# A change to a kernel

A Trainium2 kernel in raw Bass for eight cores. Each change is traced through the code before it is run; then its result is given, and at the end why.

## The inputs

From the reference program:

~~~python
kernel_name = 'mk_seq_postln_d1_jaxref_1024_1f0ce2'
~~~

The reference program's inputs, by name, type and shape, before any split over the cores:

~~~text
L0_attn_x: float32 [4, 4096, 1024]
L0_attn_W_in: float32 [1024, 1024]
L0_attn_b_in: float32 [1024]
L0_attn_B_mat: float32 [1024, 16]
L0_attn_C_mat: float32 [16, 1024]
L0_attn_W_B: float32 [1024, 1024]
L0_attn_b_B: float32 [1024]
L0_attn_W_D: float32 [1024, 1024]
L0_attn_b_D: float32 [1024]
L0_attn_W_out: float32 [1024, 1024]
L0_attn_b_out: float32 [1024]
L0_attn_W_ig: float32 [1024, 16]
L0_attn_b_ig: float32 [16]
L0_attn_W_fg: float32 [1024, 16]
L0_attn_b_fg: float32 [16]
L0_attn_gamma: float32 [1024]
L0_attn_beta: float32 [1024]
L0_ffn_w1: float32 [4096, 1024]
L0_ffn_conv_w: float32 [4096, 1, 3]
L0_ffn_conv_b: float32 [4096]
L0_ffn_w2: float32 [1024, 4096]
~~~

## The kernel

This version passes the check below. Parts that the changes do not touch are left out, as marked.

~~~python
import contextlib
import numpy as np
import ml_dtypes
import concourse.bass as bass
import concourse.mybir as mybir
from concourse.bass_utils import run_bass_kernel_spmd
F32 = mybir.dt.float32
BF16 = mybir.dt.bfloat16
I16 = mybir.dt.int16
F8 = mybir.dt.float8e4
AF = mybir.ActivationFunctionType
OP = mybir.AluOpType
AX = mybir.AxisListType.X
B, T, H, S, DH = 4, 4096, 1024, 16, 4096
EXT = T // 2 + 4
EXTP = 2176
EPS = 1e-5
NT = (EXT + 127) // 128
GM = 80
AW = 256
AWM = EXT - 7 * AW
NAG = 8
SW = 4 * AWM
RS = 5
NU = 32
NPRE = 8
GW = 256
NG = (T // 2) // GW
HW = GW + 2
NP = 16
RING = 48
MXP = 4
DQP = 10
QUANT_AT = {5: 0, 6: 1, 8: 2, 9: 3, 11: 4, 12: 5, 14: 6, 15: 7}
NSTEP = NP * (NG + 2) + 3
RQW = 384
def agroup(g):
    g0 = g * AW
    g1 = EXT if g == NAG - 1 else g0 + AW
    return g0, g1 - g0
def tile_group(t):
    g = min(t // 2, NAG - 1)
    return g, t - 2 * g
def tile_rows(t):
    return min(EXT, (t + 1) * 128) - t * 128
def group_tiles(g):
    return range(2 * g, 2 * g + 2) if g < NAG - 1 else range(2 * g, NT)
def tern_at(slot):
    k = slot - 16
# ... lines 50 to 71 stand in the diff
            s.append(tern_at(slot))
    return s
STREAM = build_stream()
# ... lines 75 to 91 stand in the diff
    def din(name, shape, dt=F32):
        return nc.dram_tensor(name, shape, dt, kind="ExternalInput").ap()
    x_tm = din("x_tm", [EXT, H])
    xo_fm = din("xo_fm", [NAG * 2 * 128, SW])
    xq_fm = din("xq_fm", [NPRE * 2 * 128, SW])
    W_in = din("W_in", [H, H])
    W_D = din("W_D", [H, H])
    W_out = din("W_out", [H, H])
# ... lines 100 to 115 left out
    qmask = din("qmask", [128, NT])
# ... lines 117 to 124 left out
    root = contextlib.ExitStack()
    st_b = contextlib.ExitStack()
    st_c = contextlib.ExitStack()
    def psum(stack, name, shape):
        return stack.enter_context(nc.psum_tensor(name, shape, F32))
# ... lines 130 to 134 left out
    off = (nc.sbuf_base + 31) // 32 * 32
    for reg, size in SIZES.items():
        start[reg] = fill[reg] = off
        off += size
# ... lines 139 to 148 left out
    dqcols = at("small", "dqcols", [128, NT])
# ... lines 150 to 155 left out
    s_qmask = at("small", "s_qmask", [128, NT])
    s_qm127 = at("small", "s_qm127", [128, NT])
# ... lines 158 to 161 left out
    tacc = at("small", "tacc", [128, 2 * NU])
# ... lines 163 to 172 left out
    for reg, n in (("win", "Win"), ("wdx", "WD"), ("wout", "Wout")):
        W_hi.append(at(reg, n + "_hi", [128, 8 * H], BF16))
        W_lo.append(at(reg, n + "_lo", [128, 8 * H], BF16))
    X_hi = [at("wdx", f"X_hi{i}", [128, 8 * AWM], BF16) for i in range(2)]
    X_lo = [at("wdx", f"X_lo{i}", [128, 8 * AWM], BF16) for i in range(2)]
# ... lines 178 to 180 left out
    pB_h = at("mid", "pB_h", [128, 8 * AWM], BF16)
    pB_l = at("mid", "pB_l", [128, 8 * AWM], BF16)
    yf = [at("mid", f"yf{i}", [128, AWM]) for i in range(2)]
    CA = at("mid", "CA", [81, H], BF16)
# ... lines 185 to 191 left out
    zS = [at("z", f"zS{i}", [128, 8 * AWM]) for i in range(2)]
# ... lines 193 to 199 left out
    ps_a = psum(st_b, "ps_a", [128, 2048])
    ps_tr = psum(st_b, "ps_tr", [128, 1024])
    ps_g = [psum(st_b, f"ps_g{i}", [128, 512]) for i in range(2)]
    st_b.close()
# ... lines 204 to 210 left out
    hpre = [at("stream", f"hpre{i}", [128, 2 * HW]) for i in range(2)]
# ... lines 212 to 215 left out
    hq_b = [at("mid", "hq_b0", [128, 32 * GW], BF16), at("z", "hq_b1", [128, 32 * GW], BF16)]
    hq_i = [at("mid", f"hq_i{i}", [128, 4 * GW], I16) for i in range(2)]
    dqs = [at("mid", f"dqs{i}", [128, HW]) for i in range(2)]
    o_t = [at("ladder", f"o_t{i}", [128, H]) for i in range(2)]
    sq_t = at("ladder", "sq_t", [128, H], BF16)
    ps_m1 = [psum(st_c, f"ps_m1_{i}", [128, 1024]) for i in range(2)]
    ps_o = psum(st_c, "ps_o", [128, 1024])
# ... lines 223 to 228 stand in the diff
    st_ld = [sem(f"st_ld{i}") for i in range(RS)]
    st_free = [sem(f"st_free{i}") for i in range(RS)]
    setup_v = sem("setup_v")
    ca_hi = sem("ca_hi")
    gt_mm = sem("gt_mm")
    gt_ev = sem("gt_ev")
    gt_tr = sem("gt_tr")
# ... lines 236 to 251 left out
    attn_mm = sem("attn_mm")
    xp_ev = sem("xp_ev")
    xp_hi = sem("xp_hi")
    xp_lo = sem("xp_lo")
    y_ev = sem("y_ev")
    y_hi = sem("y_hi")
    y_lo = sem("y_lo")
    z_ev = sem("z_ev")
# ... lines 260 to 273 left out
    dq_cp = sem("dq_cp")
# ... lines 275 to 279 left out
    h_ev = sem("h_ev")
# ... lines 281 to 301 left out
    def wait_loaded(eng, *item):
        i = PLACE[item]
        eng.wait_ge(st_ld[i % RS], 16 * (i // RS + 1))
    def wait_used(eng, *item):
        i = PLACE[item]
        eng.wait_ge(st_free[i % RS], i // RS + 1)
    def buf(*item):
        return stream[PLACE[item] % RS]
    def freed(*item):
        return st_free[PLACE[item] % RS]
# ... lines 312 to 325 stand in the diff
        eng.wait_ge(lad_g, LG * NT)
        eng.wait_ge(r1_st, 16 * NT)
        eng.wait_ge(r1q_st, 16 * (NT + 1))
    def x_index(kind, g, h):
        if kind == "xq":
            return 2 + 2 * g + h
        return h if g == 0 else 16 + 2 * g + h
# ... lines 333 to 338 left out
    def sp_tern_store(sp, w, i):
        k = (w - 1) * NU + i
# ... lines 341 to 354 left out
    def sp_stage_b(sp):
        lag = RS + 2
        for n in range(len(STREAM) + lag):
# ... lines 358 to 361 left out
            if n < len(STREAM):
# ... lines 363 to 365 left out
                if kind in ("xo", "xq"):
                    r0 = (2 * a + b) * 128
                    src = (xo_fm if kind == "xo" else xq_fm)[r0:r0 + 128, :]
# ... lines 369 to 378 left out
    def sp_group_r1q(sp, g):
        a0 = g * GW
        if g >= 2:
            sp.wait_ge(m1_mm, NP * (g - 1))
# ... lines 383 to 387 left out
    def sp_stage_c(sp):
        for i in range(4):
            sp.wait_ge(tb_st[i], 16 * NU // 4)
# ... lines 391 to 399 left out
        for i in range(4):
            sp.wait_ge(tb_st[i], 16 * 2 * NU // 4)
# ... lines 402 to 406 left out
        for L in range(1, NG + 2):
            g2 = L - 2
# ... lines 409 to 415 left out
            if L + 1 < NG:
                sp_group_r1q(sp, L + 1)
# ... lines 418 to 421 left out
        for i in range(2):
            sp.wait_ge(out_st[i], 16 * NG)
    def pe_fold_b(pe, c):
        wait_loaded(pe, "bt", 0, c)
        for nh in range(2):
            mm = pe.matmul(ps_tr[0:S, nh * 512:(nh + 1) * 512], bmt[:, c * S:(c + 1) * S],
                           buf("bt", 0, c)[:, nh * 512:(nh + 1) * 512],
                           start=(c == 0), stop=(c == 7))
        mm.then_inc(freed("bt", 0, c), 1)
    def pe_fold_rest(pe):
# ... lines 432 to 436 left out
        pe_chunk(pe, 5)
# ... lines 438 to 441 left out
        for c in range(8):
            mm = pe.matmul(ps_g[1][0:S, 1:2], bmt[:, c * S:(c + 1) * S], bbc[:, c:c + 1],
                           start=(c == 0), stop=(c == 7))
        mm.then_inc(bias_mm, 1)
        for c in range(8):
            wait_loaded(pe, "it", 0, c)
            for nh in range(2):
                mm = pe.matmul(ps_tr[0:GM, nh * 512:(nh + 1) * 512],
# ... lines 450 to 452 left out
            mm.then_inc(freed("it", 0, c), 1)
            if c in (2, 5):
                pe_chunk(pe, 6 + c // 3)
# ... lines 456 to 461 left out
    def pe_gates(pe, kind, g):
        n, bank, _ = gate_item(kind, g)
        slot = g % 2 if kind == "xo" else (g + 1) % 2
        w = agroup(g)[1] if kind == "xo" else AW
        o = ps_g[bank][0:GM, 0:w]
        if n == 0:
            pe.wait_ge(wg_lo, 1)
            pe.wait_ge(bias_v, 2)
        last = n - 2 if n <= NPRE else n - 1
        if last >= 0:
            pe.wait_ge(gate_sg, 2 * (last + 1))
            pe.wait_ge(gate_u, last + 1)
        for c in range(8):
            if c % 4 == 0:
                pe.wait_ge(x_hi, x_index(kind, g, c // 4) + 1)
                wait_used(pe, kind, g, c // 4)
            sh = WG_hi[:, c * GM:(c + 1) * GM]
            slo = WG_lo[:, c * GM:(c + 1) * GM]
            mh = X_hi[slot][:, c * AWM:c * AWM + w]
            ml = X_lo[slot][:, c * AWM:c * AWM + w]
            pe.matmul(o, sh, mh, start=(c == 0), stop=False)
            pe.matmul(o, slo, mh, start=False, stop=False)
            mm = pe.matmul(o, sh, ml, start=False, stop=(c == 7))
        mm.then_inc(gate_mm, 1)
    def pe_transposes(pe, t):
        g, si = tile_group(t)
        uw = tile_rows(t)
        pe.wait_ge(z_ev, 8 * (g + 1))
        if t >= 1:
            pe.wait_ge(lad_v, LV * (t - 1) + 4)
        for m in range(8):
            c0 = m * AWM + si * 128
            tr = pe.transpose(ps_tr[0:uw, m * 128:(m + 1) * 128],
# ... lines 495 to 506 stand in the diff
                if g == 0:
                    wait_used(pe, "w", ph, k)
                if ph == 0 and k % 4 == 0:
                    pe.wait_ge(x_hi, x_index("xo", g, k // 4) + 1)
                    wait_used(pe, "xo", g, k // 4)
                elif ph > 0:
                    pe.wait_ge((xp_lo, y_lo)[ph - 1], g * 8 + k + 1)
            mh = src_h[:, k * AWM:k * AWM + w]
            ml = src_l[:, k * AWM:k * AWM + w]
            pe.matmul(od, W_hi[ph][:, wc:wc + 128], mh, start=(k == 0), stop=False)
            pe.matmul(od, W_hi[ph][:, wc:wc + 128], ml, start=False, stop=False)
            mm = pe.matmul(od, W_lo[ph][:, wc:wc + 128], mh,
                           start=False, stop=(k == 7 and ph != 1))
        if ph == 1:
            if m == 0:
                pe.wait_ge(hs_lo, g + 1)
                pe.wait_ge(ca_hi, 4)
            mm = pe.matmul(od, CA[:, m * 128:(m + 1) * 128], hsA[g % 2][:, 0:w],
                           start=False, stop=True)
        mm.then_inc(attn_mm, 1)
    def pe_stage_b(pe):
        pe_chunk(pe, 0)
        pe.wait_ge(c_early, 16 * NEARLY)
        for c in range(8):
            pe_fold_b(pe, c)
            if c in (1, 3, 5):
                pe_chunk(pe, (c + 1) // 2)
        pe.nop().then_inc(gt_mm, 1)
        pe_chunk(pe, 4)
        pe.wait_ge(c_mid, 16 * NMID)
        pe_fold_rest(pe)
# ... lines 538 to 550 stand in the diff
                          ).then_inc(fin_mm, 1)
    def pe_m2(pe, g, j):
        si, r = divmod(j, 64)
        nh, c = divmod(r, 32)
        tn = 2 * g + si
        if j < 32 and c % 4 == 0:
            pe.wait_ge(q_cast, 8 * g + c // 4 + 1)
# ... lines 558 to 561 left out
        mm = pe.matmul(ps_o[:, nh * 512:(nh + 1) * 512],
                       hq_b[g % 2][:, c * GW + si * 128:c * GW + si * 128 + 128],
                       w2q[:, c * H + nh * 512:c * H + nh * 512 + 512],
                       start=(c == 0), stop=(c == 31))
        if c == 31:
            mm.then_inc(m2_mm, 1)
    def pe_m1(pe, L, p):
# ... lines 569 to 574 stand in the diff
            pe.wait_ge(w1_ld[p // 4], 16)
# ... lines 576 to 588 stand in the diff
            o = (t - 2 * g) * 128 + c0 - 1
            mm = pe.matmul(ps_t[:, o:o + c1 - c0],
                           dqcols[:, t:t + 1].to_broadcast([128, 128]), s_idf[:, c0:c1],
# ... lines 592 to 598 stand in the diff
        pe_dq(pe, 0)
# ... lines 600 to 607 stand in the diff
                for j in range(8 * p, 8 * p + 8):
                    pe_m2(pe, g2, j)
            if p == MXP + 1 and 0 <= q < NG:
                pe.wait_ge(mx_v, 3 * q + 2)
                if q >= 1:
                    pe.wait_ge(q_v, 8 * q)
                for si in range(2):
                    mm = pe.matmul(ps_s[:, si * 128:(si + 1) * 128],
                                   acol[q % 2][:, 4 + si:5 + si].to_broadcast([128, 128]),
                                   s_idf[:], start=True, stop=True)
# ... lines 618 to 625 stand in the diff
                for si in range(2):
                    tr = pe.transpose(ps_t[:, si * 128:(si + 1) * 128],
                                      rmax[:, si * 128:(si + 1) * 128], s_idf[:])
                tr.then_inc(mx_tr, 1)
    def dve_lo_stream(v, kind, g, h):
        slot = g % 2 if kind == "xo" else (g + 1) % 2
        s_ = slice(h * SW, (h + 1) * SW)
        v.wait_ge(x_hi, x_index(kind, g, h) + 1)
        v.tensor_sub(X_lo[slot][:, s_], buf(kind, g, h)[:], X_hi[slot][:, s_]
                     ).then_inc(freed(kind, g, h), 1)
    def dve_lo_weight(v, wi, c):
        s_ = slice(c * H, (c + 1) * H)
        v.wait_ge(w_hi, wi * 8 + c + 1)
        v.tensor_sub(W_lo[wi][:, s_], buf("w", wi, c)[:, 0:H], W_hi[wi][:, s_]
                     ).then_inc(freed("w", wi, c), 1)
    def dve_u(v, kind, g):
        n, bank, st = gate_item(kind, g)
        w = agroup(g)[1] if kind == "xo" else AW
        u = gs[st][64:80, AWM:AWM + w]
        v.wait_ge(gate_sg, 2 * n + 2)
        if kind == "xq" and g >= 2:
            v.wait_ge(scan_v, scan_index("xq", g - 2) + 1)
        if kind == "xo" and g >= 1:
            v.wait_ge(scan_v, scan_index("xo", g - 1) + 1)
        v.scalar_tensor_tensor(u, ps_g[bank][0:S, 0:w], bG[0:S, :], gs[st][32:48, 0:w],
                               OP.add, OP.mult).then_inc(gate_u, 1)
    def dve_scan(v, kind, g):
        n, bank, st = gate_item(kind, g)
        k = scan_index(kind, g)
        w = agroup(g)[1] if kind == "xo" else AW
        if kind == "xq" and g == 0:
            init = 0.0
        elif kind == "xo" and g == 0:
            init = hs0[:]
        else:
            pst = 1 + (g - 1) % 2 if kind == "xq" else gate_item("xo", g - 1)[2]
            pw = AW
            init = gs[pst][0:S, pw - 1:pw]
            v.wait_ge(scan_v, k)
        v.wait_ge(gate_u, n + 1)
        if kind == "xo" and g >= 2:
            v.wait_ge(hs_lo, g - 1)
        v.tensor_tensor_scan(gs[st][0:S, 0:w], gs[st][64:80, 0:w],
                             gs[st][64:80, AWM:AWM + w], init, OP.mult, OP.add
                             ).then_inc(scan_v, 1)
    def dve_hs_lo(v, g):
        w = agroup(g)[1]
        v.wait_ge(hs_hi, 2 * g + 2)
        v.tensor_sub(hsA[g % 2][32:48, 0:w], gs[g % 2][0:S, 0:w], hsA[g % 2][0:S, 0:w]
                     ).then_inc(hs_lo, 1)
    def dve_start(v):
# ... lines 677 to 681 left out
        for h in range(2):
            dve_lo_stream(v, "xo", 0, h)
# ... lines 684 to 697 left out
        for slot in range(5):
            dve_slot(v, slot)
# ... lines 700 to 702 left out
        dve_slot(v, 5)
# ... lines 704 to 707 left out
        for slot in (6, 7):
            dve_slot(v, slot)
# ... lines 710 to 714 left out
        for i in range(NPRE):
            dve_lo_stream(v, "xq", i, 0)
            if i == 0:
                dve_u(v, "xo", 0)
            else:
                dve_u(v, "xq", i - 1)
# ... lines 721 to 724 left out
                dve_scan(v, "xq", i - 1)
        dve_u(v, "xq", NPRE - 1)
        dve_scan(v, "xq", NPRE - 1)
# ... lines 728 to 733 left out
        dve_scan(v, "xo", 0)
        for c in range(8):
            if c == 4:
                dve_hs_lo(v, 0)
            dve_lo_weight(v, 1, c)
    def dve_tile(v, slot):
        t = tile_piece(slot, 1)
        if t is not None:
# ... lines 742 to 751 left out
        t = tile_piece(slot, 2)
        if t is not None:
# ... lines 754 to 759 left out
        t = tile_piece(slot, 3)
        if t is not None:
# ... lines 762 to 766 left out
        t = tile_piece(slot, 4)
        if t is not None:
# ... lines 769 to 776 left out
        t = tile_piece(slot, 7)
        if t is not None:
# ... lines 779 to 781 left out
        t = tile_piece(slot, 8)
        if t is not None:
# ... lines 784 to 786 left out
        t = tile_piece(slot, 9)
        if t is not None:
# ... lines 789 to 794 left out
    def dve_unit(v, slot):
        u = tern_at(slot - 1)
        if u and u[0] == "t2":
            k = (u[1] - 1) * NU + u[2]
            v.wait_ge(t2_sc, k + 1)
            if k >= 2:
                v.wait_ge(t2_cast, k - 1)
# ... lines 802 to 817 stand in the diff
            v.tensor_reduce(tsum[:], tacc[:].rearrange("p (c t) -> p c t", c=2), AX, OP.add
                            ).then_inc(fin_v, 1)
        if slot == FIN_SLOT + 1:
            v.wait_ge(fin_mm, 1)
            v.tensor_scalar(s_mean[:], ps_g[1][:, 0:2], 1.0 / (H * DH), 1e-5, OP.mult,
                            OP.max).then_inc(fin_v, 1)
            v.wait_ge(fin_v, 2)
# ... lines 825 to 835 stand in the diff
            if g >= 2 and m == 0:
                v.wait_ge(tr_pe, 2 * (g - 1))
            v.tensor_scalar(zS[g % 2][:, s_], od, s_binc[:, m:m + 1], None, OP.add
# ... lines 839 to 853 stand in the diff
            v.wait_ge(attn_mm, slot + 1)
# ... lines 855 to 866 stand in the diff
        for i in range(2):
            m = 2 * p + i
            k = 2 * n + i
            h = hpre[n % 2][:, i * HW:(i + 1) * HW]
            sa = sc_a[n % 2][:, i * GW:(i + 1) * GW]
            v.wait_ge(conv_a, k + 1)
            v.scalar_tensor_tensor(sa, h[:, 0:GW], s_cw[:, m:m + 1], sa, OP.mult, OP.add
                                   ).then_inc(conv_c, 1)
        for i in range(2):
            m = 2 * p + i
            k = 2 * n + i
            h = hpre[n % 2][:, i * HW:(i + 1) * HW]
# ... lines 879 to 882 left out
    def dve_evict(v, L, p):
        n = NP * L + p
        v.wait_ge(m1_mm, n + 1)
        if p == 0:
            v.wait_ge(dq_cp, L + 1)
        if n >= 2:
            v.wait_ge(conv_a, 2 * (n - 1))
# ... lines 890 to 896 stand in the diff
        ac = acol[q % 2]
        v.wait_ge(mx_tr, q + 1)
        v.tensor_reduce(ac[:, 0:2], ps_t[:, 0:GW].rearrange("p (c t) -> p c t", c=2),
                        AX, OP.max).then_inc(mx_v, 1)
        v.wait_ge(mx_v, 3 * q + 1)
        v.reciprocal(ac[:, 2:4], ac[:, 0:2]).then_inc(cw_v, 1)
        v.wait_ge(cw_v, 2 + q)
# ... lines 904 to 906 left out
    def dve_quant(v, q, j):
# ... lines 908 to 913 left out
        v.wait_ge(conv_s, NP * q + 2 * j + 2)
# ... lines 915 to 919 left out
    def dve_max(v, L, p):
        n = NP * L + p
        v.wait_ge(h_abs, n + 1)
        c = (NP + 1) * L + p
        if p == 0:
            if L >= 1:
# ... lines 926 to 932 left out
        if p == NP - 1:
            v.wait_ge(h_max, c + 1)
            if L >= 1:
                v.wait_ge(mx_tr, L)
            v.tensor_tensor(rmax[:], rmax2[:, 0:GW], rmax2[:, GW:2 * GW], op=OP.max
                            ).then_inc(h_max, 1)
    def dve_o_half(v, tn, nh):
        g, si = divmod(tn, 2)
        s_ = slice(nh * 512, (nh + 1) * 512)
        v.wait_ge(m2_mm, 2 * tn + nh + 1)
        if nh == 0:
            v.wait_ge(r1g_ld[tn % 2], 16 * (tn // 2 + 1))
            if tn >= 2:
                v.wait_ge(o_nrm, tn - 1)
        v.scalar_tensor_tensor(o_t[tn % 2][:, s_], ps_o[:, s_], acol[g % 2][:, 6 + si:7 + si],
                               o_t[tn % 2][:, s_], OP.mult, OP.add,
# ... lines 949 to 955 stand in the diff
        v.tensor_scalar(s_cw[:, 0:96], s_convw[:, 0:96], s_mean[:, 0:1], None, OP.mult
                        ).then_inc(cw_v, 1)
        v.wait_ge(cw_v, 1)
        for i in range(NSTEP):
            L, p = divmod(i, NP)
            q = L - 1
            if p == MXP + 1 and 0 <= q < NG:
# ... lines 963 to 968 stand in the diff
                dve_conv(v, i - 1)
            if 2 <= i <= NP * NG + 1:
                dve_max(v, *divmod(i - 2, NP))
            k = (i - 4) // 4 - 2 * NP // 4
# ... lines 973 to 979 stand in the diff
        wait_loaded(a, kind, g, h)
        if kind == "xq" and g == 1:
            a.wait_ge(attn_mm, 8)
            a.wait_ge(gate_mm, 1)
        elif kind == "xq" and g >= 2:
            a.wait_ge(gate_mm, gate_item("xq", g - 2)[0] + 1)
# ... lines 986 to 992 stand in the diff
        a.activation(W_hi[wi][:, c * H:(c + 1) * H], buf("w", wi, c)[:, 0:H], AF.Copy
                     ).then_inc(w_hi, 1)
    def act_gates(a, kind, g):
        n, bank, st = gate_item(kind, g)
        w = agroup(g)[1] if kind == "xo" else AW
        a.wait_ge(gate_mm, n + 1)
        if kind == "xq" and g >= 2:
            a.wait_ge(scan_v, scan_index("xq", g - 2) + 1)
        if kind == "xo" and g >= 1:
            a.wait_ge(scan_v, scan_index("xo", g - 1))
        for r in (slice(32, 48), slice(64, 80)):
            a.activation(gs[st][r, 0:w], ps_g[bank][r, 0:w], AF.Sigmoid, bias=bG[r, :]
                         ).then_inc(gate_sg, 1)
    def act_hs_hi(a, g):
# ... lines 1007 to 1013 stand in the diff
    def act_xtm_load(a, t):
        if t >= 1:
            a.wait_ge(lad_v, LV * (t - 1) + 5)
        else:
            a.wait_ge(ca_hi, 4)
        e = tile_rows(t)
        a.dma_start(out=xtm[0:e, :], in_=x_tm[t * 128:t * 128 + e, :]).then_inc(xtm_ld, 16)
    def act_start(a):
        for dst, src in ((s_binc, b_in_cols), (bmt, B_cols), (wigt, ig_cols), (wfgt, fg_cols)):
            a.dma_start(out=dst[:], in_=src[:]).then_inc(c_early, 16)
        act_hi_stream(a, "xo", 0, 0)
        act_hi_stream(a, "xo", 0, 1)
# ... lines 1026 to 1028 left out
        a.activation(CA[0:32, :], xtm[0:32, :], AF.Copy).then_inc(ca_hi, 1)
        a.activation(CA[32:64, :], xtm[32:64, :], AF.Copy).then_inc(ca_hi, 1)
        a.activation(t_s[64:81, :].bitcast(BF16)[:, 0:H], xtm[64:81, :], AF.Copy
                     ).then_inc(ca_hi, 1)
        for slot in range(4):
# ... lines 1034 to 1037 left out
        a.activation(t_s[0:S, :], ps_tr[0:S, :], AF.Copy).then_inc(gt_ev, 1)
        for slot in range(4, 8):
# ... lines 1040 to 1042 left out
        a.activation(t_s[0:GM, :], ps_tr[0:GM, :], AF.Copy).then_inc(wgt_ev, 1)
        a.wait_ge(wgt_tr, 1)
        a.activation(WG_hi[:].rearrange("p (c t) -> p c t", c=2),
                     ps_tr[:].rearrange("p (c t) -> p c t", c=2)[:, :, 0:4 * GM], AF.Copy
                     ).then_inc(wg_hi, 1)
        for i in range(NPRE):
            act_hi_stream(a, "xq", i, 0)
            act_hi_stream(a, "xq", i, 1)
            if i == 0:
                act_gates(a, "xo", 0)
            else:
                act_gates(a, "xq", i - 1)
        act_gates(a, "xq", NPRE - 1)
        for c in range(8):
            if c == 4:
                act_hs_hi(a, 0)
            act_hi_weight(a, 1, c)
    def act_tile(a, slot):
        t = tile_piece(slot, 4)
        if t is not None and t + 1 < NT:
            act_xtm_load(a, t + 1)
        t = tile_piece(slot, 6)
        if t is not None:
            e = tile_rows(t)
            a.wait_ge(lad_g, LG * t + 6)
            if t >= 1:
                a.wait_ge(r1_st, 16 * t)
            a.activation(ab[0:e, :], t_s[0:e, :], AF.Abs, bias=lc[0:e, 4:5]
                         ).then_inc(lad_a, 1)
        t = tile_piece(slot, 8)
        if t is not None:
            e = tile_rows(t)
            a.wait_ge(lad_v, LV * t + 9)
            a.wait_ge(lad_g, LG * t + 7)
            a.activation(ab[0:e, :], t_s[0:e, :], AF.Identity, bias=lc[0:e, 5:6],
                         scale=lc[0:e, 3:4]).then_inc(lad_a, 1)
            a.wait_ge(lad_a, LA * t + 2)
            a.dma_start(out=r1_hbm[t * 128:t * 128 + e, :], in_=ab[0:e, :]
                        ).then_inc(r1_st, 16)
        t = tile_piece(slot, 10)
        if t is not None:
            e = tile_rows(t)
            a.wait_ge(lad_v, LV * t + 11)
            a.wait_ge(r1q_st, 16 * (t + 1))
            a.activation(q_b[0:e, :], q_i[0:e, :], AF.Copy).then_inc(lad_a, 1)
            a.wait_ge(lad_a, LA * (t + 1))
# ... lines 1089 to 1103 stand in the diff
        if u:
            k = (u[1] - 1) * NU + u[2]
            wait_loaded(a, *u)
            d = buf(*u)[:, 0:1024]
            if u[0] == "t1":
                a.activation(d, d, AF.Abs, accum_out=tacc[:, k:k + 1]).then_inc(freed(*u), 1)
            else:
                if k == 0:
                    a.wait_ge(fin_v, 3)
                a.activation(d, d, AF.Identity, scale=trec[:, u[1] - 1:u[1]]
# ... lines 1114 to 1127 stand in the diff
            if c >= 2:
# ... lines 1129 to 1142 stand in the diff
        a.wait_ge(h_ev, n + 1)
        if n >= 2:
            a.wait_ge(conv_s, n - 1)
        for i in range(2):
            m = 2 * p + i
            a.activation(sc_a[n % 2][:, i * GW:(i + 1) * GW],
                         hpre[n % 2][:, i * HW + 1:i * HW + 1 + GW], AF.Identity,
                         bias=s_convb[:, m:m + 1], scale=s_cw[:, 32 + m:33 + m]
                         ).then_inc(conv_a, 1)
# ... lines 1152 to 1157 stand in the diff
        a.activation(hact[:, c0:c0 + 2 * GW], sc_a[n % 2][:], AF.Silu).then_inc(conv_s, 1)
        a.wait_ge(conv_s, n + 1)
        if n >= 2:
            a.wait_ge(h_max, (NP + 1) * ((n - 2) // NP) + (n - 2) % NP + 1)
        a.activation(habs[n % 2][:], hact[:, c0:c0 + 2 * GW], AF.Abs).then_inc(h_abs, 1)
    def act_cast(a, q, j):
        J = 8 * q + j
# ... lines 1165 to 1167 left out
        a.activation(hq_b[q % 2][:, j * 1024:(j + 1) * 1024], hq_i[J % 2][:], AF.Copy
# ... lines 1169 to 1176 left out
        a.wait_ge(o_col, OC * (tn + 1))
        a.activation(o_t[tn % 2][:], o_t[tn % 2][:], AF.Identity, bias=tcl[tn % 2][:, 9:10],
                     scale=tcl[tn % 2][:, 8:9]).then_inc(o_nrm, 1)
    def act_dq(a, g):
        a.wait_ge(dq_mm, g + 1)
        if g >= 2:
            a.wait_ge(h_ev, NP * (g - 1))
# ... lines 1184 to 1197 stand in the diff
                act_silu(a, i - 1)
            if p in QUANT_AT and 0 <= q < NG:
                act_cast(a, q, QUANT_AT[p])
            tn = (i - 9) // 8 - 2 * NP // 8
            if i % 8 == 1 and 0 <= tn < 2 * NG:
                act_o_square(a, tn)
# ... lines 1204 to 1213 stand in the diff
        slot = g % 2 if kind == "xo" else (g + 1) % 2
        s_ = slice(h * SW, (h + 1) * SW)
        gp.wait_ge(x_hi, x_index(kind, g, h) + 1)
        gp.tensor_sub(X_lo[slot][:, s_], buf(kind, g, h)[:], X_hi[slot][:, s_]
                      ).then_inc(freed(kind, g, h), 1)
    def pool_tile(gp, slot):
        t = tile_piece(slot, 0)
        if t is not None:
# ... lines 1222 to 1225 left out
        t = tile_piece(slot, 2)
        if t is not None:
# ... lines 1228 to 1234 left out
        t = tile_piece(slot, 5)
        if t is not None:
# ... lines 1237 to 1248 left out
        t = tile_piece(slot, 7)
        if t is not None:
# ... lines 1251 to 1260 left out
        t = tile_piece(slot, 8)
        if t is not None:
            e, b = tile_rows(t), LG * t
            gp.wait_ge(lad_v, LV * t + 10)
            gp.tensor_tensor(lc[0:e, 10:11], lc[0:e, 9:10], lc[0:e, 3:4], op=OP.mult
                             ).then_inc(lad_g, 1)
            gp.wait_ge(lad_g, b + 11)
            gp.tensor_tensor(lc[0:e, 11:12], lc[0:e, 10:11], s_qm127[0:e, t:t + 1],
                             op=OP.mult).then_inc(lad_g, 1)
    def pool_stage_b(gp):
        for i in range(NPRE):
# ... lines 1272 to 1278 stand in the diff
                k = (u[1] - 1) * NU + u[2]
                wait_used(gp, *u)
                if k >= 4:
                    gp.wait_ge(tb_st[k % 4], 16 * (k // 4))
# ... lines 1283 to 1288 stand in the diff
            if tn >= 2:
                gp.wait_ge(o_nrm, tn - 1)
            gp.tensor_tensor(c[:, 3:4], c[:, 0:1], c[:, 1:2], op=OP.add).then_inc(o_col, 1)
            gp.wait_ge(o_col, b + 1)
            gp.tensor_scalar(c[:, 4:5], c[:, 3:4], -1.0 / H, None, OP.mult
                             ).then_inc(o_col, 1)
            gp.wait_ge(o_col, b + 2)
# ... lines 1296 to 1328 left out
    root.close()
# ... lines 1330 to 1335 left out
def make_in_maps(inputs):
# ... lines 1337 to 1394 left out
    for c in range(8):
        b, half = c // 2, c % 2
        s = half * 2048
        lo, hi = s - 2, s + 2048 + 2
        xe = np.zeros((EXT, H), f32)
        a, bb = max(0, lo), min(T, hi)
        xe[a - lo:bb - lo] = x[b, a:bb]
        qm = np.zeros((EXTP,), f32)
        qm[a - lo:bb - lo] = 1.0
        m = dict(shared)
        m["x_tm"] = xe
        m["xo_fm"] = halves(np.stack([xe[g * AW:g * AW + AWM] for g in range(NAG)]))
# ... lines 1407 to 1411 left out
        m["qmask"] = np.ascontiguousarray(qm.reshape(NT, 128).T)
        m["hsel"] = np.full((GM, 1), float(half), f32)
        in_maps.append(m)
# ... lines 1415 to 1424 left out
~~~

## The check

Each version is built for the chip and then run in the instruction-level simulator with its race detector on. The run must end, and the outputs must be finite and agree with the reference within bounds. A version can fail by a data race, a semaphore race, a deadlock, NaN or inf, wrong values, a read of memory that it has not written, or a refusal by the build. The simulator fills memory that was never written with NaN and refuses most reads of bytes that still belong to an earlier tile. The race detector takes semaphore waits and drains, with what follows from them, as order. Queue order serves between TensorE's matmuls and transposes, except in the row-tile case below; on another engine it does not order a compute instruction's write after an earlier compute instruction's read, whatever the distance. It also counts as data races, when nothing orders them, two engines on one PSUM bank and 32-partition quadrant, reads included; two matmuls from different row tiles of one tiling mode into one bank and quadrant; and two Pool instructions in which different Q7 cores both read or both write the same 16 partitions, the cores being counted from each operand's start partition. A wait on an engine's compute instruction covers its earlier compute instructions. Most reads of SBUF or PSUM bytes last written under another tensor's name are refused, padding included.

## Change 1, to the kernel above

~~~diff
--- before.py
+++ after.py
@@ -50,22 +50,38 @@
     if 0 <= k < 2 * NU:
         return "t1", 1 + k // NU, k % NU
     p, m = divmod(slot - T2_SLOT, 8)
-    k = 6 * p + m - 1
-    if p >= 0 and 1 <= m <= 6 and k < 2 * NU:
+    k = 7 * p + m - 3
+    if p >= 0 and m < 7 and 0 <= k < 2 * NU:
         return "t2", 1 + k // NU, k % NU
     return None
-T2_SLOT = 24 + 2 * NU
+T2_SLOT = 16 + 2 * NU
 FIN_SLOT = 16 + 2 * NU
+NSLOT = 24 * NAG
+TAIL = 24 * (NAG - 2)
+FS = NSLOT - 16
+def slot_chunk(slot):
+    if slot < TAIL:
+        return slot // 24, slot // 8 % 3, slot % 8
+    k = (slot - TAIL) // 8
+    return NAG - 2 + k % 2, k // 2, slot % 8
+def phase_end(g, ph):
+    if g < NAG - 2:
+        return 24 * g + 8 * (ph + 1)
+    return TAIL + 16 * ph + 8 * (g - NAG + 2) + 8
+XO_AT, GATE_AT = {}, {}
+for _g in range(1, NAG):
+    _x, _t = (24 * _g - 14, 24 * _g - 4) if _g < NAG - 1 else (TAIL + 1, TAIL + 12)
+    XO_AT[_x], XO_AT[_x + 2] = (_g, 0), (_g, 1)
+    GATE_AT[_t] = _g
 def build_stream():
     s = [("xo", 0, 0), ("xo", 0, 1)]
     s += [("w", 0, c) for c in range(8)]
     s += [("bt", 0, c) for c in range(8)] + [("it", 0, c) for c in range(8)]
     s += [("xq", i, h) for i in range(NPRE) for h in range(2)]
     s += [("w", 1, c) for c in range(8)]
-    for slot in range(8, 24 * NAG):
-        g, r = divmod(slot, 24)
-        if r in (10, 12) and g + 1 < NAG:
-            s.append(("xo", g + 1, (r - 10) // 2))
+    for slot in range(8, NSLOT):
+        if slot in XO_AT:
+            s.append(("xo",) + XO_AT[slot])
         if slot < 16:
             s.append(("w", 2, slot - 8))
         if tern_at(slot):
@@ -75,17 +91,13 @@
 PLACE = {item: i for i, item in enumerate(STREAM)}
 def unit_block(w, i):
     return ((i // 4) * 128, (i % 4) * 1024) if w == 1 else (i * 128, 0)
-TILE_SLOTS = {0: 0, 9: 1}
-def tile_piece(slot, off):
-    g, r = divmod(slot, 24)
-    if g < NAG:
-        for first, si in TILE_SLOTS.items():
-            if r - off == first and g >= 1:
-                return 2 * (g - 1) + si
-        return None
-    v = slot - 24 * NAG - off
-    return 2 * (NAG - 1) + v // 9 if v >= 0 and v % 9 == 0 and v // 9 < 3 else None
-NSLOT = 24 * NAG
+TILE_AT = {24 * (g + 1) + 9 * i: 2 * g + i for g in range(NAG - 2) for i in range(2)}
+TILE_AT.update({NSLOT - 8 + 9 * i: 2 * (NAG - 2) + i for i in range(NT - 2 * (NAG - 2))})
+def tile_piece(place, off):
+    return TILE_AT.get(place - off)
+def step_places(i):
+    return (FS + i,) if i < 8 else (FS + 2 * i - 8, FS + 2 * i - 7)
+LADDER_STEPS = 2 * NP
 LADDER_STEPS = 30
 def build_nc():
     nc = bass.Bass("TRN2", target_bir_lowering=False)
@@ -223,6 +235,10 @@
     ps_t = psum(st_c, "ps_t", [128, 512])
     ps_s = psum(st_c, "ps_s", [128, 512])
     st_c.close()
+    st_d = contextlib.ExitStack()
+    ps_below = psum(st_d, "ps_below", [128, 3072])
+    ps_ts = psum(st_d, "ps_ts", [128, 1024])
+    st_d.close()
     c_early = sem("c_early")
     c_mid = sem("c_mid")
     c_late = sem("c_late")
@@ -312,14 +328,23 @@
     def wait_slot(eng, n):
         if n < 4:
             return
-        g, r = divmod(n - 4, 24)
-        ph, m = divmod(r, 8)
+        g, ph, m = slot_chunk(n - 4 if n < FS + 4 else n - 2)
         eng.wait_ge((xp_ev, y_ev, z_ev)[ph], g * 8 + m + 1)
+    def attn_bank(slot):
+        return slot % 4 if slot < FS else slot % 2
+    def xp_bufs(g):
+        return (X_hi[0], X_lo[0]) if g == NAG - 1 else (pB_h, pB_l)
+    def y_bufs(g):
+        if g < NAG - 2:
+            return X_hi[g % 2], X_lo[g % 2]
+        return (X_hi[1], X_lo[1]) if g == NAG - 2 else (pB_h, pB_l)
+    def m1_bank(n):
+        return ps_ts if n < NP and n % 2 == 0 else ps_m1[n % 2]
     def wait_stream_done(eng):
         for item in STREAM[-RS:]:
             wait_used(eng, *item)
     def wait_attention(eng, ph):
-        eng.wait_ge(attn_mm, 24 * (NAG - 1) + 8 * (ph + 1))
+        eng.wait_ge(attn_mm, phase_end(NAG - 1, ph))
     def wait_ladder(eng):
         eng.wait_ge(lad_v, LV * NT)
         eng.wait_ge(lad_a, LA * NT)
@@ -495,12 +520,12 @@
                               zS[g % 2][:, c0:c0 + uw], s_idf[:])
         tr.then_inc(tr_pe, 1)
     def pe_chunk(pe, slot):
-        g, r = divmod(slot, 24)
-        ph, m = divmod(r, 8)
+        g, ph, m = slot_chunk(slot)
         g0, w = agroup(g)
-        od = ps_a[:, (slot % 4) * 512:(slot % 4) * 512 + w]
+        b = attn_bank(slot)
+        od = ps_a[:, b * 512:b * 512 + w]
         wait_slot(pe, slot)
-        src_h, src_l = (pB_h, pB_l) if ph == 1 else (X_hi[g % 2], X_lo[g % 2])
+        src_h, src_l = ((X_hi[g % 2], X_lo[g % 2]), xp_bufs(g), y_bufs(g))[ph]
         for k in range(8):
             wc = k * H + m * 128
             if m == 0:
@@ -538,13 +563,12 @@
         pe_gates(pe, "xo", 0)
         for i in range(NPRE):
             pe_gates(pe, "xq", i)
-        for slot in range(8, NSLOT):
+        for slot in range(8, FS):
             pe_chunk(pe, slot)
             if tile_piece(slot, 0) is not None:
                 pe_transposes(pe, tile_piece(slot, 0))
-            g, r = divmod(slot, 24)
-            if r == 20 and g + 1 < NAG:
-                pe_gates(pe, "xo", g + 1)
+            if slot in GATE_AT:
+                pe_gates(pe, "xo", GATE_AT[slot])
             if slot == FIN_SLOT:
                 pe.wait_ge(fin_v, 1)
                 pe.matmul(ps_g[1][:, 0:2], s_ones[:], tsum[:], start=True, stop=True
@@ -569,6 +593,12 @@
         n = NP * L + p
         if n >= 2:
             pe.wait_ge(h_ev, n - 1)
+        if n == 0:
+            pe.wait_ge(dq_cp, 1)
+        if n == 1:
+            pe.wait_ge(y_ev, 8 * NAG)
+        if n == NP:
+            pe.wait_ge(z_ev, 8 * NAG)
         if p == 0:
             pe.wait_ge(r1t_ld[L % 2], 128 * (L // 2 + 1))
         if L == 0 and p % 4 == 0:
@@ -576,13 +606,15 @@
         for i in range(2):
             m = 2 * p + i
             for c in range(8):
-                mm = pe.matmul(ps_m1[n % 2][:, i * 512:i * 512 + HW],
+                mm = pe.matmul(m1_bank(n)[:, i * 512:i * 512 + HW],
                                w1q[:, c * DH + m * 128:c * DH + m * 128 + 128],
                                r1qg[L % 2][:, c * RQW + 1:c * RQW + 1 + HW],
                                start=(c == 0), stop=(c == 7))
         mm.then_inc(m1_mm, 1)
     def pe_dq(pe, g):
         pe.wait_ge(lad_g, LG * (2 * g + 3))
+        if g == 1:
+            pe.wait_ge(h_ev, NP)
         if g >= 2:
             pe.wait_ge(mx_v, 3 * (g - 2) + 1)
         for t, c0, c1 in ((2 * g, 1, 128), (2 * g + 1, 0, 128), (2 * g + 2, 0, 3)):
@@ -592,7 +624,6 @@
                            start=True, stop=True)
         mm.then_inc(dq_mm, 1)
     def pe_stage_c(pe):
-        pe.wait_ge(z_ev, 8 * NAG)
         pe.wait_ge(gate_sg, 2 * (NPRE + NAG))
         pe.wait_ge(gate_u, NPRE + NAG)
         pe.wait_ge(fin_v, 2)
@@ -600,8 +631,12 @@
         for i in range(NP * (NG + 2)):
             L, p = divmod(i, NP)
             q, g2 = L - 1, L - 2
-            if tile_piece(NSLOT + i, 0) is not None:
-                pe_transposes(pe, tile_piece(NSLOT + i, 0))
+            if i < NP:
+                pe_chunk(pe, FS + i)
+            if i < LADDER_STEPS:
+                for place in step_places(i):
+                    if tile_piece(place, 0) is not None:
+                        pe_transposes(pe, tile_piece(place, 0))
             if i == 2 * NP:
                 pe.wait_ge(lad_v, LV * NT)
             if g2 >= 0:
@@ -618,8 +653,8 @@
                 mm.then_inc(s2_bc, 1)
             if L < NG:
                 pe_m1(pe, L, p)
-            if p == DQP and L + 1 < NG:
-                pe_dq(pe, L + 1)
+            if i == NP or L >= 1 and p == DQP and L + 1 < NG:
+                pe_dq(pe, 1 if i == NP else L + 1)
             if p == MXP and 0 <= q < NG:
                 pe.wait_ge(h_max, (NP + 1) * (q + 1))
                 pe.wait_ge(dq_cp, min(L, NG - 1) + 1)
@@ -802,16 +837,15 @@
             v.tensor_scalar(tk[k % 2][:], buf(*u)[:, 0:1024], 1.49, -1.49, OP.min, OP.max
                             ).then_inc(freed(*u), 1)
     def dve_beside(v, slot):
-        g, r = divmod(slot, 24)
-        if r in (11, 13) and g + 1 < NAG:
-            dve_lo_stream(v, "xo", g + 1, (r - 11) // 2)
+        if slot - 1 in XO_AT:
+            dve_lo_stream(v, "xo", *XO_AT[slot - 1])
         if 8 <= slot < 16:
             dve_lo_weight(v, 2, slot - 8)
-        if r == 22 and g + 1 < NAG:
-            dve_u(v, "xo", g + 1)
-            dve_scan(v, "xo", g + 1)
-        if r == 0 and 1 <= g < NAG:
-            dve_hs_lo(v, g)
+        if slot - 2 in GATE_AT:
+            dve_u(v, "xo", GATE_AT[slot - 2])
+            dve_scan(v, "xo", GATE_AT[slot - 2])
+        if slot - 4 in GATE_AT:
+            dve_hs_lo(v, GATE_AT[slot - 4])
         if slot == FIN_SLOT:
             for i in range(2 * NU - RS, 2 * NU):
                 wait_used(v, "t1", 1 + i // NU, i % NU)
@@ -825,11 +859,11 @@
             v.reciprocal(trec[:], s_mean[:]).then_inc(fin_v, 1)
         dve_tile(v, slot)
     def dve_slot(v, slot):
-        g, r = divmod(slot, 24)
-        ph, m = divmod(r, 8)
+        g, ph, m = slot_chunk(slot)
         g0, w = agroup(g)
         s_ = slice(m * AWM, m * AWM + w)
-        od = ps_a[:, (slot % 4) * 512:(slot % 4) * 512 + w]
+        b = attn_bank(slot)
+        od = ps_a[:, b * 512:b * 512 + w]
         c = g * 8 + m
         if ph == 0:
             v.wait_ge(attn_mm, slot + 1)
@@ -839,15 +873,16 @@
                             ).then_inc(xp_ev, 1)
             dve_unit(v, slot)
             v.wait_ge(xp_hi, c + 1)
-            v.tensor_sub(pB_l[:, s_], zS[g % 2][:, s_], pB_h[:, s_]).then_inc(xp_lo, 1)
+            hi, lo = xp_bufs(g)
+            v.tensor_sub(lo[:, s_], zS[g % 2][:, s_], hi[:, s_]).then_inc(xp_lo, 1)
             dve_beside(v, slot)
         elif ph == 1:
             dve_unit(v, slot)
             if m < 7:
                 dve_beside(v, slot)
             v.wait_ge(y_hi, c + 1)
-            v.tensor_sub(X_lo[g % 2][:, s_], yf[m % 2][:, 0:w], X_hi[g % 2][:, s_]
-                         ).then_inc(y_lo, 1)
+            hi, lo = y_bufs(g)
+            v.tensor_sub(lo[:, s_], yf[m % 2][:, 0:w], hi[:, s_]).then_inc(y_lo, 1)
             if m == 7:
                 dve_beside(v, slot)
         else:
@@ -855,12 +890,13 @@
             v.wait_ge(xp_ev, 8 * (g + 1))
             v.scalar_tensor_tensor(zS[g % 2][:, s_], od, s_boutc[:, m:m + 1],
                                    zS[g % 2][:, s_], OP.add, OP.add).then_inc(z_ev, 1)
-            dve_unit(v, slot)
-            dve_beside(v, slot)
+            if slot < FS:
+                dve_unit(v, slot)
+                dve_beside(v, slot)
     def dve_stage_b(v):
         dve_start(v)
         v.wait_ge(c_late, 16 * NLATE)
-        for slot in range(8, NSLOT):
+        for slot in range(8, FS):
             dve_slot(v, slot)
     def dve_conv(v, n):
         p = n % NP
@@ -890,7 +926,7 @@
             v.wait_ge(conv_d, 2 * (n - 1))
         v.scalar_tensor_tensor(
             hpre[n % 2][:].rearrange("p (c t) -> p c t", c=2),
-            ps_m1[n % 2][:].rearrange("p (c t) -> p c t", c=2)[:, :, 0:HW], 1.0,
+            m1_bank(n)[:].rearrange("p (c t) -> p c t", c=2)[:, :, 0:HW], 1.0,
             dqs[L % 2][:, None, :].to_broadcast([128, 2, HW]),
             OP.mult, OP.mult).then_inc(h_ev, 1)
     def dve_mx(v, q):
@@ -949,7 +985,7 @@
                                accum_out=tcl[tn % 2][:, nh:nh + 1]).then_inc(o_ev, 1)
     def dve_stage_c(v):
         wait_stream_done(v)
-        wait_attention(v, 2)
+        wait_attention(v, 1)
         v.wait_ge(t2_cast, 2 * NU)
         for i in range(4):
             v.wait_ge(tb_st[i], 16 * 2 * NU // 4)
@@ -963,6 +999,8 @@
                 dve_mx(v, q)
             if p in QUANT_AT and 0 <= q < NG:
                 dve_quant(v, q, QUANT_AT[p])
+            if i < NP:
+                dve_slot(v, FS + i)
             if i < NP * NG:
                 dve_evict(v, L, p)
             if 1 <= i <= NP * NG:
@@ -973,7 +1011,8 @@
             if i % 4 == 0 and 0 <= k < 4 * NG:
                 dve_o_half(v, k // 2, k % 2)
             if i < LADDER_STEPS:
-                dve_tile(v, NSLOT + i)
+                for place in step_places(i):
+                    dve_tile(v, place)
     def act_hi_stream(a, kind, g, h):
         slot = g % 2 if kind == "xo" else (g + 1) % 2
         s_ = slice(h * SW, (h + 1) * SW)
@@ -986,7 +1025,7 @@
         elif kind == "xo" and g == 1:
             a.wait_ge(gate_mm, gate_item("xq", 6)[0] + 1)
         elif kind == "xo" and g >= 2:
-            a.wait_ge(attn_mm, 24 * (g - 1))
+            a.wait_ge(attn_mm, phase_end(g - 2, 2))
         a.activation(X_hi[slot][:, s_], buf(kind, g, h)[:], AF.Copy).then_inc(x_hi, 1)
     def act_hi_weight(a, wi, c):
         wait_loaded(a, "w", wi, c)
@@ -1007,7 +1046,7 @@
         w = agroup(g)[1]
         a.wait_ge(scan_v, scan_index("xo", g) + 1)
         if g >= 2:
-            a.wait_ge(attn_mm, 24 * (g - 2) + 16)
+            a.wait_ge(attn_mm, phase_end(g - 2, 1))
         for r in (0, 64):
             a.activation(hsA[g % 2][r:r + S, 0:w], gs[g % 2][0:S, 0:w], AF.Copy
                          ).then_inc(hs_hi, 1)
@@ -1089,15 +1128,14 @@
             a.dma_start(out=r1q_hbm[t * 128:t * 128 + e, :], in_=q_b[0:e, :]
                         ).then_inc(r1q_st, 16)
     def act_beside(a, slot):
-        g, r = divmod(slot, 24)
-        if r in (10, 12) and g + 1 < NAG:
-            act_hi_stream(a, "xo", g + 1, (r - 10) // 2)
+        if slot in XO_AT:
+            act_hi_stream(a, "xo", *XO_AT[slot])
         if 8 <= slot < 16:
             act_hi_weight(a, 2, slot - 8)
-        if r == 21 and g + 1 < NAG:
-            act_gates(a, "xo", g + 1)
-        if r == 23 and g + 1 < NAG:
-            act_hs_hi(a, g + 1)
+        if slot - 1 in GATE_AT:
+            act_gates(a, "xo", GATE_AT[slot - 1])
+        if slot - 3 in GATE_AT:
+            act_hs_hi(a, GATE_AT[slot - 3])
         if slot == 20:
             act_xtm_load(a, 0)
         u = tern_at(slot)
@@ -1114,14 +1152,13 @@
                              ).then_inc(t2_sc, 1)
         act_tile(a, slot)
     def act_slot(a, slot):
-        g, r = divmod(slot, 24)
-        ph, m = divmod(r, 8)
+        g, ph, m = slot_chunk(slot)
         g0, w = agroup(g)
         s_ = slice(m * AWM, m * AWM + w)
         c = g * 8 + m
         if ph == 0:
             a.wait_ge(xp_ev, c + 1)
-            a.activation(pB_h[:, s_], zS[g % 2][:, s_], AF.Copy).then_inc(xp_hi, 1)
+            a.activation(xp_bufs(g)[0][:, s_], zS[g % 2][:, s_], AF.Copy).then_inc(xp_hi, 1)
         elif ph == 1:
             od = ps_a[:, (slot % 4) * 512:(slot % 4) * 512 + w]
             a.wait_ge(attn_mm, slot + 1)
@@ -1129,14 +1166,14 @@
                 a.wait_ge(y_lo, c - 1)
             a.activation(yf[m % 2][:, 0:w], od, AF.Tanh).then_inc(y_ev, 1)
             a.wait_ge(y_ev, c + 1)
-            a.activation(X_hi[g % 2][:, s_], yf[m % 2][:, 0:w], AF.Copy).then_inc(y_hi, 1)
+            a.activation(y_bufs(g)[0][:, s_], yf[m % 2][:, 0:w], AF.Copy).then_inc(y_hi, 1)
         act_beside(a, slot)
     def act_stage_b(a):
         act_start(a)
         a.wait_ge(pad_v, 1)
         a.dma_start(out=r1q_hbm[EXT:EXTP, :], in_=q_b[0:EXTP - EXT, :]
                     ).then_inc(r1q_st, 16)
-        for slot in range(8, NSLOT):
+        for slot in range(8, FS):
             act_slot(a, slot)
     def act_tap(a, n):
         p = n % NP
@@ -1152,6 +1189,8 @@
     def act_silu(a, n):
         c0 = (n % (RING // 2)) * 2 * GW
         a.wait_ge(conv_d, 2 * n + 2)
+        if n == NP:
+            wait_attention(a, 2)
         if n >= RING // 2:
             a.wait_ge(q_v, (n - RING // 2) // 2 + 1)
             a.wait_ge(h_abs, n - RING // 2 + 1)
@@ -1184,14 +1223,14 @@
         a.activation(dqs[g % 2][:], ps_t[:, 0:HW], AF.Copy).then_inc(dq_cp, 1)
     def act_stage_c(a):
         wait_stream_done(a)
-        wait_attention(a, 2)
+        wait_attention(a, 1)
         a.wait_ge(t2_cast, 2 * NU)
         a.wait_ge(cw_v, 1)
         for i in range(NSTEP):
             L, p = divmod(i, NP)
             q = L - 1
-            if i == 0:
-                act_dq(a, 0)
+            if i in (0, NP):
+                act_dq(a, i // NP)
             if i < NP * NG:
                 act_tap(a, i)
             if 1 <= i <= NP * NG:
@@ -1204,10 +1243,11 @@
             tn = (i - 10) // 8 - 2 * NP // 8
             if i % 8 == 2 and 0 <= tn < 2 * NG:
                 act_o_norm(a, tn)
-            if p == DQP + 1 and L + 1 < NG:
+            if L >= 1 and p == DQP + 1 and L + 1 < NG:
                 act_dq(a, L + 1)
             if i < LADDER_STEPS:
-                act_tile(a, NSLOT + i)
+                for place in step_places(i):
+                    act_tile(a, place)
             if i == LADDER_STEPS:
                 wait_ladder(a)
     def pool_lo_stream(gp, kind, g, h):
@@ -1272,7 +1312,7 @@
             pool_lo_stream(gp, "xq", i, 1)
         gp.wait_ge(setup_v, 5)
         gp.wait_ge(c_late, 16 * NLATE)
-        for slot in range(8, NSLOT + LADDER_STEPS):
+        for slot in range(8, FS):
             pool_tile(gp, slot)
             u = tern_at(slot - 1)
             if u and u[0] == "t2":
@@ -1283,6 +1323,9 @@
                 gp.tensor_copy(tb[k % 4][:], tk[k % 2][:], saturate=False
                                ).then_inc(t2_cast, 1)
     def pool_stage_c(gp):
+        for i in range(LADDER_STEPS):
+            for place in step_places(i):
+                pool_tile(gp, place)
         for tn in range(2 * NG):
             c, b = tcl[tn % 2], OC * tn
             gp.wait_ge(o_ev, 2 * tn + 2)
~~~

### Trace

1. The diff, hunk by hunk.
 - Slot maps: T2_SLOT becomes 80 with seven t2 units per eight slots. NSLOT = 192, TAIL = 144, FS = 176. The last two groups are interleaved by phase. New: XO_AT, GATE_AT, `slot_chunk`, `phase_end`.
 - TILE_AT and `step_places` replace TILE_SLOTS. `LADDER_STEPS = 2 * NP` stands above the surviving `LADDER_STEPS = 30`.
 - PSUM views `ps_below` (banks 0-5) and `ps_ts` (banks 6-7).
 - `wait_slot`, `attn_bank`, `xp_bufs`, `y_bufs`, `m1_bank`, `wait_attention`.
 - PE: `pe_chunk` banks and sources, stage B cut at FS, waits in `pe_m1` and `pe_dq`. The opening `z_ev` wait of `pe_stage_c` is removed, and chunks FS+i are issued in stage C.
 - DVE: beside work, lo buffers, evictions of FS+i in stage C, `m1_bank` in `dve_evict`.
 - ACT: `phase_end` waits, buffers, `act_dq` times, a wait in `act_silu`.
 - Pool: ladder pieces move to `pool_stage_c`.

2. Slot order. `slot_chunk` gives 144-151 as (6, phase 0), 152-159 as (7, 0), 160-167 as (6, 1), 168-175 as (7, 1), 176-183 as (6, 2), 184-191 as (7, 2). `phase_end(7, 1)` = 144+16+8+8 = 176 and `phase_end(7, 2)` = 192. `phase_end(5, 2)` = 144, so `act_hi_stream` for xo 7 at slots 145 and 147 waits until group 5 has finished with X_hi[1]. These agree.

3. Tail buffers. Could xp of group 7 in X_hi[0] overwrite group 6's stream? The write at slot 152 follows `xp_ev`, which follows `attn_mm` 153; group 6 phase 0 ended at count 152. y of group 6 goes to X_hi[1] after `attn_mm` 161, and group 7 phase 0 ended at 160. y of group 7 goes to pB after 169, and group 6 phase 1 ended at 168. All closed by `attn_mm`.

4. Ternary units. First t2: p = 0, m = 3, slot 83, k = 0. Last: k = 63 means 7p+m = 66, so p = 9, m = 3, slot 155. Pool and DVE look at slot-1 and stop at 175, so all 64 are issued. The t1 slots remain 16-79, so the two kinds do not overlap.

5. PSUM of m1 in stage C. For n < 16, even n uses `ps_ts` (banks 6-7) and odd n uses `ps_m1[1]` (banks 2-3). `pe_dq(pe, 0)` writes `ps_t`, bank 6; n = 0 waits `dq_cp` 1, which is after ACT's copy. n = 1 waits `y_ev` 64, so ACT has left banks 2-3 of the attention. n = 16 goes to `ps_m1[0]`, banks 0-1, after `z_ev` 64. `pe_dq(1)` at i = 16 returns to bank 6 after `h_ev` 16. These banks are guarded.

6. Attention banks in stage C. `attn_bank` returns `slot % 4` below FS and `slot % 2` from FS on. So 176 uses bank 0, 177 bank 1, 178 bank 0, 179 bank 1, 180 bank 0. Each write must wait for the last reader of its bank. `wait_slot` reads
 `slot_chunk(n - 4 if n < FS + 4 else n - 2)`.
 - n = 176: slot 172, (7, 1, 4), `y_ev` >= 61. Slot 172 used bank 0. Closed.
 - n = 177: slot 173, `y_ev` >= 62, bank 1. Closed.
 - n = 178: 178 < 180, so slot 174, (7, 1, 6), `y_ev` >= 63. Slot 174 used bank 2. The previous user of bank 0 is slot 176, read by DVE in `zS ... od ...` with `z_ev` 49.
 - n = 179: slot 175, `y_ev` >= 64, bank 3; the previous user of bank 1 is slot 177.
 - n = 180: slot 178, `z_ev` >= 51. Correct again.
 The distance changes at FS+4, although the bank period changes at FS, so 178 and 179 carry no wait for the DVE reads of 176 and 177.

7. Does another wait order PE's write of slot 178 after DVE's read of slot 176? PE's printed sequence is: waits on `gate_sg`, `gate_u`, `fin_v` 2; `pe_dq(0)` on `lad_g`; chunk 176; m1 n = 0 with `dq_cp` 1, `r1t_ld`, `w1_ld[0]`; chunk 177; m1 n = 1 with `y_ev` 64; chunk 178.
 - `dq_cp` 1 comes from ACT at i = 0, whose last wait on DVE is `cw_v` 1, incremented before DVE's loop and so before `dve_slot(v, FS)`.
 - `y_ev` is ACT work of phase 1.
 - `h_ev` 1 is waited on by m1 n = 2, which is issued after chunk 178, since `pe_chunk(pe, FS + i)` precedes `pe_m1` in the step.
 - No ladder transpose falls before step 8: tile 12 is at place 184.
 - The y waits inside `pe_chunk` apply only to m = 0.
 - The load semaphores come from SP, whose waits are partly left out; no printed line ties them to `z_ev` 49.
 Nothing shown orders the pair.

8. Slot 179: m1 n = 2 supplies `h_ev` 1, which covers DVE's `dve_evict` of n = 0, hence slot 176. `dve_slot(v, 177)` comes after that eviction on DVE, so the read of bank 1 also stays uncovered. The removed line `pe.wait_ge(z_ev, 8 * NAG)` is not behind either one. The Trainium skill's PSUM page says that TensorE and VectorE on one bank and quadrant at once collide, with no arbitration. Here the matmul with `start=(k == 0)` may also overwrite the value that DVE is to add into `zS`.

9. Ladder length. The second assignment stands last, so LADDER_STEPS = 30. NT = 17; TILE_AT puts tiles 12-16 at 184, 193, 202, 211, 220. `step_places(29)` = (226, 227). Tile 16 needs pieces 7 at 227, 8 at 228, 9 at 229, 10 at 230. Places 228-231 belong to steps 30 and 31, which never run.

10. Consequence: for tile 16, ACT never issues its store to `r1_hbm` (piece 8) nor its cast (piece 10). `wait_ladder` at i = 30 asks `lad_a` >= LA * NT and `r1_st` >= 16 * 17. Both stop short, so ACT hangs there. PE's wait `lad_v >= LV * NT` at i = 32 may hang too; piece 9's lines are left out.

11. Ranking. Two faults stand. The hang is certain, but ACT reaches it at step 30 of stage C. The unordered bank 0 accesses come at step 2, and the detector goes by semaphore order, so they count whatever the timing. The race should be reported first: PE's matmuls of slot 178 against DVE's read of slot 176 in `ps_a` bank 0, with the ladder hang as the fault behind it.

Verdict before the run: it fails with a data race (chance of passing: 2 in 100).

### Result

The version failed with a data race.

~~~text
PsumBankConflict: PSUM bank conflict (core 0): PE WRITE(ps_a) and the earlier DVE READ(ps_a) both use PSUM bank 0, partitions 0-31, and nothing orders them: the earlier instruction is DVE instruction #545 and engine PE is only synchronized with DVE instructions through #544.
Prior Instruction I-11342 : DVE TensorScalarPtr out=[dt.float32@zS0_108_set:[[2080, 128], [1, 256]]] in=[dt.float32@ps_a_set:[[2048, 128], [1, 256]], dt.float32@s_boutc_59_set:[[8, 128], [1, 1]], dt.float32@zS0_108_set:[[2080, 128], [1, 256]]] op0=AluOpType.add reverse0=False op1=AluOpType.add reverse1=False apply_transpose=False is_tensor_scalar_addr=False is_scalar_tensor_tensor=True is_tensor_tensor_scan=False negate_second_output=False  update:S[z_ev]++1
Current Instruction I-6282 :  PE Matmult out=[dt.float32@ps_a_set:[[2048, 128], [1, 256]]] in=[dt.bfloat16@X_hi1_79_set:[[2080, 128], [1, 256]], dt.bfloat16@Wout_hi_76_set+256:[[8192, 128], [1, 128]]] start_tensor_calc=True stop_tensor_calc=False tile_size=(128, 128) tile_position=(0, 0) 
~~~

## Trying a fix

Step 6 found it: Wout_hi+256 with X_hi1 is slot 178, DVE #545 is slot 176's `z_ev` read of bank 0, and PE is ordered only through #544. The switch to `n - 2` belongs at FS+2. The surviving `LADDER_STEPS = 30` of steps 9 and 10 is mended too.

~~~diff
--- before.py
+++ after.py
@@ -99,5 +99,5 @@
     return (FS + i,) if i < 8 else (FS + 2 * i - 8, FS + 2 * i - 7)
 LADDER_STEPS = 2 * NP
-LADDER_STEPS = 30
+LADDER_STEPS = 2 * NP
 def build_nc():
     nc = bass.Bass("TRN2", target_bir_lowering=False)
@@ -329,5 +329,5 @@
         if n < 4:
             return
-        g, ph, m = slot_chunk(n - 4 if n < FS + 4 else n - 2)
+        g, ph, m = slot_chunk(n - 4 if n < FS + 2 else n - 2)
         eng.wait_ge((xp_ev, y_ev, z_ev)[ph], g * 8 + m + 1)
     def attn_bank(slot):
~~~

Slots 178 and 179 now wait for `z_ev` 49 and 50, which DVE gives in steps 0 and 1 without needing those chunks. The former `y_ev` 64 bound still stands through m1 n = 1. With 32 steps the places reach 231, so tile 16's piece 10 at 230 runs before `wait_ladder`. The main risk is a buffer shared through a left-out region, now that phase 2 overlaps stage C. Chance of passing: 77 in 100.

The patched version passed the check.

The run confirms that the first race is gone and that no later fault remains in the simulator; the patched version was not run on a chip. The `FS + 2` line cures the race and adds only the order that two banks need, so the change stays whole. Given up is PE's freedom to start slots 178 and 179 before DVE has read slots 176 and 177. The two hunks ran together, so the ladder hunk is not proven alone.

## Why change 1 failed

The check decides the race: two engines on one PSUM bank and quadrant, reads included, need an order from semaphore waits or drains. The wait before a slot's matmul, or another wait before it, must cover the read of the slot that last used the bank: slot 172 for slot 176, but slot 176 for slot 178. In the first kernel `slot % 4` and `n - 4` matched at every slot, and `pe_stage_c` opened behind `z_ev` 64.

The second fault falls under the rule that the run must end: a wait for `LA * NT` needs every tile's pieces issued before it. In the first kernel tile 16's last piece fell at step 28 of 30.

A chip can be harmed by the race. The Trainium skill's PSUM page says that such a collision is not arbitrated, raises an error and mostly returns wrong data to the reader; a matmul of slot 178 that came first could also overwrite the sum unread. How often the timing allows it is not run.

The trace in hindsight. The verdict before the run was right. Steps 6 and 7 decided it: the wait of slot 178 on slot 174, and the list of PE's other waits, none reaching DVE's read of slot 176. The message confirms that pair.

Step 7 left the SP load semaphores open because lines are left out; the message settles that they give no order here. Step 8's pair on bank 1, slots 179 and 177, was not reported by itself, since the run stopped at the first pair; the same repaired line covers it.

The second fault, steps 9 and 10, was never reached by a failing run. The patched version runs 32 steps, so place 230 falls in step 31, before `wait_ladder`. Its pass agrees with those steps but does not show the hang.

To carry over. When a change alters a PSUM bank rotation from some slot on, compute for each of the first slots after the switch which slot last used its bank, and check that its wait, or another wait before it, covers that slot's reader.
